# A change to a kernel

A Trainium2 kernel in raw Bass. Each change is traced through the code before it is run; then its result is given, and at the end why.

## The inputs

From the reference program:

~~~python
kernel_name = 'mk_adaln_ffn_d2_seqx_r4_59dd1c'
~~~

The reference program's inputs, by name, type and shape:

~~~text
x: float32 [8, 256, 512]
itok_Bx257_0_4111: int32 [8, 257]
itok_B_37_3939: int32 [8]
itok_B_0_6: int32 [8]
L0_cond_Wq: float32 [512, 512]
L0_cond_Wk: float32 [256, 512]
L0_cond_Wv: float32 [256, 512]
L0_cond_Wo: float32 [512, 512]
L0_cond_q_norm_scale: float32 [64]
L0_cond_k_norm_scale: float32 [64]
L0_cond_k_blocks: float32 [4112, 4, 16, 64]
L0_cond_v_blocks: float32 [4112, 4, 16, 64]
L0_ffn_gate_w: float32 [8, 512]
L0_ffn_W: float32 [512, 512]
L0_ffn_atoms: float32 [64, 4096]
L0_ffn_expert_atom_weights: float32 [8, 64]
L0_ffn_importance: float32 [8, 4096]
L0_ffn_mask_idx: int32 [4096]
L1_cond_W: float32 [512, 512]
L1_cond_A: float32 [8, 16, 512]
L1_cond_Bm: float32 [8, 512, 16]
L1_cond_scalings: float32 [8]
L1_ffn_gate_w: float32 [512, 8]
L1_ffn_fc1_w: float32 [8, 512, 512]
L1_ffn_fc1_b: float32 [8, 512]
L1_ffn_fc2_w: float32 [8, 512, 512]
L1_ffn_fc2_b: float32 [8, 512]
L1_ffn_alpha: float32 [8]
~~~

## The kernel

This version passes the check below. Parts that the changes do not touch are left out, as marked.

~~~python
import numpy as np
import concourse.bass as bass
from concourse import mybir
from contextlib import ExitStack
F32 = mybir.dt.float32
BF16 = mybir.dt.bfloat16
I32 = mybir.dt.int32
ALU = mybir.AluOpType
ACT = mybir.ActivationFunctionType
AX = mybir.AxisListType.X
P = 128
NB, T, D = 8, 256, 512
N = NB * T
NT = N // P
KC = D // P
NH, NG, HD = 8, 4, 64
# ... lines 17 to 26 left out
RMS_EPS = 1e-6
THETA = 10000.0
NE = 8
NS = 4096
ST = NS // P
NTILE = (2 * N + NE * (P - 1)) // P
PAIRS = (NTILE + 1) // 2
BOTH, LAST = (0, 1), tuple(range(NTILE - 2 * (PAIRS - 1)))
# ... lines 35 to 42 left out
KD = NG * HD
HEADS = (0, 2, 1, 3, 4, 6, 5, 7)
def words(region, off, dims, dt=F32, parts=P):
    n = int(np.prod(dims))
    a = region[0:parts, off:off + n]
    if dt != F32:
        a = a.bitcast(dt)
    if len(dims) == 1:
        return a
    names = "abcd"[:len(dims)]
    return a.rearrange(f"p ({' '.join(names)}) -> p {' '.join(names)}",
                       **{c: int(d) for c, d in zip(names[1:], dims[1:])})
def program(nc, d):
    ctx = ExitStack()
    with ctx:
        def sb(name, shape, dt=F32):
            return ctx.enter_context(nc.sbuf_tensor(name, shape, dt))
# ... lines 60 to 64 left out
        R2 = sb("R2", [P, 16384])
# ... lines 66 to 68 left out
        wq = words(R1, 2048, [KC, D])
        tabq_a = words(R1, 4096, [NT, HD])
        tabq_b = words(R1, 5120, [NT, HD])
        rq_a = words(R1, 6144, [D])
        rq_b = words(R1, 6656, [D])
        sq_q = [words(R2, 5120 + D // 2 * s, [D // 2], BF16) for s in range(2)]
        xq = words(R1, 7168, [KC, 2 * P])
        eq_all = words(R1, 8192, [ST, P])
        mask_bc = words(R1, 12288, [NS], I32)
        table_bc = words(R3, 0, [BLK + NB * NBLK + 24], I32)
        hits = words(R3, 2112, [NC, 3, NB * SW])
        jrow_i = words(R3, 6500, [NJ], I32)
# ... lines 81 to 85 left out
        tile_ii = words(R3, 7700, [NTILE], I32)
        raw_wo = words(R4, 0, [KC, D])
        raw_w1 = words(R4, 2048, [KC, D])
# ... lines 89 to 98 stand in the diff
        ang2 = words(R2, 9472, [NT, HD // 2])
        xt = [words(region, base, [KC, 4 * P]) for region, base in ((R2, 10752), (R1, 8192), (R1, 10240))]
        kv_out = [words(R2, base, [D]) for base in (12800, 13312, 4096, 4608)]
# ... lines 102 to 108 stand in the diff
        q_in = words(R2, 2048, [2, D])
        q_t = [words(R2, 3072 + 1024 * s, [4, T]) for s in range(2)]
        msk_s = [words(R2, 12800 + KW * s, [KW]) for s in range(4)]
        prob = [words(R2, 5888 + KW * s, [KW]) for s in range(4)]
        prob_t = [words(R2, base, [4, NJ // P - 1, P]) for base in (7424, 14336)]
        mask = words(R2, 8960, [2, KW])
        beyond = words(R2, 9728, [NJ])
        o_t = [words(R2, base, [KC, P]) for base in (10240, 15872)]
        stage = [words(R2, 10752 + 1024 * s, [1024]) for s in range(2)]
# ... lines 118 to 128 left out
        fc1 = words(R2, 0, [KC, NE, D])
# ... lines 130 to 157 left out
        first = sb("first", [P, NB])
# ... lines 159 to 166 left out
        gains = sb("gains", [P, 2, HD])
        inv_f = sb("inv_f", [P, HD // 2])
# ... lines 169 to 177 left out
        old_idx = sb("old_idx", [P, 2 * NB], I32)
        new_idx = sb("new_idx", [P, NC * NB], I32)
        ms_i = sb("ms_i", [P, ST], I32)
        ms_f = sb("ms_f", [P, ST])
        cell_i = sb("cell_i", [P, ST], I32)
        cell_j = sb("cell_j", [P, ST], I32)
        cell_f = sb("cell_f", [P, ST])
        dup = sb("dup", [P, ST])
# ... lines 186 to 194 stand in the diff
        nw_t = sb("nw_t", [P, 16])
        q_scale = sb("q_scale", [P, 2, 16])
        nmx = sb("nmx", [P, 16])
        sums = sb("sums", [P, 16])
# ... lines 199 to 204 stand in the diff
        chosen_e = sb("chosen_e", [P, 2, 2, NE])
        t3 = dup[:].rearrange("p (c t e) -> p c t e", c=2, t=2)
        rr = sb("rr", [P, 2, 2])
# ... lines 208 to 218 left out
        tok_i = sb("tok_i", [P, 2], I32)
# ... lines 220 to 222 left out
        nti = sb("nti", [P, NE], I32)
        ntf = [sb(f"ntf{i}", [P, NE]) for i in range(4)]
        slot_f = sb("slot_f", [P, 2, 2])
        slot_i = sb("slot_i", [P, 2, NT], I32)
        ex_c = sb("ex_c", [P, NTILE, NE])
        ex_f = sb("ex_f", [P, NTILE])
        ex_i = sb("ex_i", [P, NTILE], I32)
        ex_r = edge[:].rearrange("p a b c -> p (a b c)")[:, 0:2 * PAIRS]
        row_i = sb("row_i", [P, NTILE], I32)
        tile_io = sb("tile_io", [P, NTILE])
        ps = ctx.enter_context(nc.psum_tensor("ps", [P, 8, 512], F32))
# ... lines 234 to 240 left out
            if len(dims) == 1:
                return a
            return a.rearrange("p (a b) -> p a b", b=int(dims[-1]))
# ... lines 244 to 250 stand in the diff
        for name in ("mstage kvd kvc "
                     "l_in l_tx l_xt l_mm l_ye l_st k_in k_tx k_xt k_w k_m1 k_hg k_m2 k_ye k_yb k_st "
                     "c_in c_x1 c_tx c_xt c_xa c_xe c_h c_x2 c_g c_st").split():
            S2[name] = sem2(name)
        S4 = {name: [sem(f"{name}_{i}") for i in range(4)] for name in ("x_in", "p1k")}
# ... lines 256 to 262 stand in the diff
                "after": ("h2", "rt")}
        NO, NF, NM, NL = (len(USES[k]) for k in ("open", "first", "mid", "last"))
        def uses(B):
            kind = "open" if B < 0 else "first" if B == 0 else "mid" if B < NB - 1 else "last" if B < NB else "after"
            base = 0 if B < 0 else NO if B == 0 else NO + NF + NM * (min(B, NB - 1) - 1) + (NL if B == NB else 0)
            return {x: base + n for n, x in enumerate(USES[kind])}
# ... lines 269 to 279 left out
        def _(sp):
# ... lines 281 to 288 left out
            for dst, src in (
# ... lines 290 to 294 left out
                sp.dma_start(dst, src).then_inc(S["p0_dma"], 16)
            sp.dma_start(imp, d["imp_t"].rearrange("(p t) e -> p t e", t=ST)).then_inc(S["imp_d"], 16)
# ... lines 297 to 300 left out
            def load_q(b):
                sp.dma_start(xq, xt_v[:, :, 2 * b:2 * b + 2, :]).then_inc(S["xq"], 16)
            sp.wait_ge(S4["x_in"][2], 16)
            sp.dma_start(wq, d["wqkv_t"].rearrange(chunked, p=P)[:, :, 0:D]).then_inc(S["w_q"], 16)
            sp.wait_ge(S["kv_mm"], 4)
            load_x(3)
            for x in range(2):
                sp.dma_start(atoms[64 * x:64 * x + 64, :], d["atoms"][:, NS // 2 * x:NS // 2 * (x + 1)]).then_inc(S["atoms_d"], 16)
# ... lines 309 to 316 left out
            for t in range(NT):
                sp.wait_ge(S["p1o"], t + 1)
# ... lines 319 to 326 left out
            for k in range(KC):
                for x in range(2):
# ... lines 329 to 335 stand in the diff
            sp.dma_start(d["m_buf"][CELLS:CELLS + P, :], zero[:, 0:NE]).then_inc(S["zdone"], 16)
            for b in range(NB):
                if b + 2 < NB:
                    sp.wait_ge(S["bk"], uses(b)["p1"] + 1)
                    load_q(b + 2)
                if b == 5:
                    sp.wait_ge(S["mscat"], 16 * ST)
                    for m in range(2):
                        fetch_m(m)
                sp.wait_ge(S["s_pv"], 4 * b + 2)
# ... lines 346 to 350 left out
                for m in range(2, 6) if b == 5 else range(6, 10) if b == 6 else ():
                    sp.wait_ge(S["m_done"], m - 1)
                    fetch_m(m)
            for m in range(10, 16):
                sp.wait_ge(S["m_done"], m - 1)
# ... lines 356 to 411 left out
        def _(po):
            po.iota(iot[:, 0:32], [[1, 32]], base=0, channel_multiplier=0)
            po.iota(iot[:, 32:33], [[0, 1]], base=0, channel_multiplier=1)
            po.iota(tile_ii, [[1, NTILE]], base=0, channel_multiplier=0)
            po.iota(jrow_i, [[1, NJ]], base=-WIN, channel_multiplier=0)
# ... lines 417 to 420 left out
            po.affine_select(out=ident[:], in_=ident[:], compare_op=ALU.not_equal, fill=1.0, base=0,
# ... lines 422 to 430 left out
            po.affine_select(out=tri[:], in_=tri[:], compare_op=ALU.is_gt, fill=0.0, base=0,
                             pattern=[[1, P]], channel_multiplier=-1)
            po.affine_select(out=band[:], in_=band[:], compare_op=ALU.is_gt, fill=1.0, base=0,
                             pattern=[[1, KW]], channel_multiplier=-1)
            po.drain()
            po.affine_select(out=band[:], in_=band[:], compare_op=ALU.is_ge, fill=1.0, base=WIN,
# ... lines 437 to 442 stand in the diff
            po.dma_start(gate0[:], d["gate0_t"].rearrange(chunked, p=P)).then_inc(S["raw_dma"], 16)
            po.dma_start(gate1[:], d["gate1"].rearrange(chunked, p=P)).then_inc(S["raw_dma"], 16)
# ... lines 445 to 447 left out
            def old_rows(b):
                for c in range(2):
                    col = c * NB + b
                    po.indirect_dma_start(out=kv[b % 2][:, c, :], out_offset=None, in_=d["kv_pool"],
                                          in_offset=bass.IndirectOffsetOnAxis(ap=old_idx[:, col:col + 1], axis=0)
                                          ).then_inc(S2["kvc"][b % 2], 16)
            def new_rows(b):
                po.wait_ge(S["idx_n"], 1 if b < 2 else 2 if b < 5 else 3)
                for c in (2, 3):
                    col = c * NB + b
                    po.indirect_dma_start(out=kv[b % 2][:, c, :], out_offset=None, in_=d["new_kv"],
                                          in_offset=bass.IndirectOffsetOnAxis(ap=new_idx[:, col:col + 1], axis=0)
# ... lines 460 to 478 stand in the diff
                po.wait_ge(S2["kvc"][b % 2], 32 * (b // 2 + 1))
                for c in range(2):
# ... lines 481 to 488 left out
            def cells(t):
                if t:
                    po.wait_ge(S["mscat"], 16 * t)
                po.indirect_dma_start(out=d["m_buf"],
# ... lines 493 to 506 stand in the diff
            scales(1)
            po.wait_ge(S["cell_ok"], 1)
            po.wait_ge(S["zdone"], 16 * 9)
            for b in range(1, NB):
# ... lines 511 to 514 left out
                if b + 1 < NB:
                    po.wait_ge(S["s_pv"], 4 * b)
                    old_rows(b + 1)
# ... lines 518 to 521 left out
                elif add:
# ... lines 523 to 572 left out
        def _(pe):
            def chunks(out, lhs, rhs, first=True, last=True):
                for k in range(KC):
                    m = pe.matmul(out, lhs(k), rhs(k), start=(k == 0 and first), stop=(k == KC - 1 and last))
                return m
            def turn4(out, src):
                for k in range(KC):
                    m = pe.transpose(out[:, k * P:(k + 1) * P], src[:, k * P:(k + 1) * P], ident[:])
# ... lines 581 to 583 left out
            for t in range(NT):
                if t % 4 == 0:
                    pe.wait_ge(S4["x_in"][t // 4], 16)
                wait(pe, S["kv_nr"], t - 7)
                chunks(ps[:, t % 8, :], lambda k: xt[t // 4 % 3][:, k, t % 4 * P:(t % 4 + 1) * P], lambda k: wkv[:, k, :]).then_inc(S["kv_mm"], 1)
            bk, bc = S["bk"], S["bc"]
            def turn_k4(out, s, p):
# ... lines 591 to 600 stand in the diff
                wait(pe, bc, at[f"q{qt}"])
                turn4(ps[:, 0, :], q_in[:, qt, :]).then_inc(bk, 1)
            def turn_k(at, p, s):
                wait(pe, bc, at[f"k{p}"])
                turn_k4(ps[:, 0, :], s, p).then_inc(bk, 1)
            def dots(B, j, s):
                wait(pe, S["s_mx"], 16 * B + 2 * j - 2)
                for u in (2 * j, 2 * j + 1):
                    qt, h = u // NH, HEADS[u % NH]
                    g = h // 2
                    base, p, jj = 64 * (g % 2), g // 2, (g // 2) * 2 + h % 2
                    pe.matmul(ps[:, 2 + u % 4, 0:KW], q_t[s][base:base + 64, jj, qt * P:(qt + 1) * P],
                              k_t[s][base:base + 64, p, qt * P:qt * P + KW], start=True, stop=True).then_inc(S["s_dot"], 1)
            def turn_p(B, u):
                wait(pe, S["s_sc"], 16 * B + u + 1)
                wait(pe, S["s_pe"], 16 * B + u - 1)
                for c in range(3):
                    m = pe.transpose(ps[:, 6 + u % 2, c * P:(c + 1) * P], prob[u % 4][:, c * P:(c + 1) * P], ident[:])
                m.then_inc(S["s_pt"], 1)
            def mix(B, m, s):
                qt = m // 2
# ... lines 622 to 627 stand in the diff
                        n = pe.matmul(ps[HD * x:HD * (x + 1), 1, KC // 2 * P * (m % 2):KC // 2 * P * (m % 2 + 1)].rearrange("p (i q) -> p i q", q=P),
                                      kv[s][:, qt + c, g * HD:(g + 1) * HD], prob_t[m % 2][:, x::2, c, :], start=(c == 0), stop=(c == 2))
                n.then_inc(S["s_pv"], 1)
            def half(x, b):
                lo, hi = (0, D // 2) if x[0] == "a" else (D // 2, DG)
                return chunks(ps[:, b, 0:hi - lo], lambda k: o_t[int(x[1]) % 2][:, k, :], lambda k: w_o[:, k, lo:hi])
            def project(at, x, outs):
# ... lines 635 to 640 stand in the diff
                wait(pe, bc, at["ct"])
                for t in range(ST):
                    m = pe.matmul(ps[:, 0, t * (NE + 1):(t + 1) * (NE + 1)], eq_all[:, t, :], wgt[:, t, :], start=True, stop=True)
                m.then_inc(bk, 1)
            def count(at, n):
                wait(pe, S["r_sel"], n)
                wait(pe, bc, at["rt"])
                sel = selb16[:].rearrange("p t e -> p (t e)")
                pe.matmul(ps[:, 0, 0:2 * NE], tri[:], sel, start=True, stop=True)
                pe.matmul(ps[:, 0, 2 * NE:4 * NE], ones[:], sel, start=True, stop=True).then_inc(bk, 1)
# ... lines 651 to 661 stand in the diff
                        turn_q(at, 2 * B + 1)
                    if j == 2 and not last:
                        project_q(at, 2 * B + 2)
                    if j == 4 and not last:
                        project_q(at, 2 * B + 3)
                    if j == 4 and last:
                        project(at, "h1", 2 * B)
                    if j == 6 and not last:
                        turn_q(at, 2 * B + 2)
                    if j == 7 and not last:
                        turn_k(at, 1, 1 - s)
                    if j == 7 and last:
                        count(at, B)
                    for u in (2 * j - 2, 2 * j - 1):
                        if u >= 0 or not first:
                            turn_p(B if u >= 0 else B - 1, u % 16)
                    if j == 1 and not first:
# ... lines 679 to 681 left out
                    if j == 1 and not first:
                        project(at, "h0", 2 * B - 1)
                    if j == 3 and not first:
# ... lines 685 to 687 left out
                    if j == 5 and first:
                        cell_sums(at)
                    if j == 6 and not last:
                        pe.wait_ge(S2["kvd"][1 - s], 64 * ((B + 1) // 2 + 1))
                        turn_k(at, 0, 1 - s)
                    if j == 7 and mid:
                        count(at, B)
                    if j == 7 and last:
                        project(at, "a2", 2 * B + 1)
            opening = uses(-1)
# ... lines 698 to 705 stand in the diff
                    chunks(ps[HD * x:HD * (x + 1), 1, k * NE:(k + 1) * NE], lambda o: raw_wo[:, o, col:col + HD], lambda o: gate0[:, o, :])
                chunks(ps[:, 1, 64 + k * NE:64 + (k + 1) * NE], lambda o: raw_w1[:, o, k * P:(k + 1) * P],
                       lambda o: gate1[:, o, :])
# ... lines 709 to 730 stand in the diff
                turn_p(NB - 1, u)
            project(at, "h2", 2 * NB - 1)
            mix(NB - 1, 3, 1)
            pe.wait_ge(S["s_ot"], 2 * NB)
            half("h1", 2).then_inc(S["e_in"], 1)
            half("a1", 3).then_inc(S["e_in"], 1)
            count(at, NB)
            pe.wait_ge(S["r_ok"], 1)
            pe.wait_ge(S["m_done"], 16)
# ... lines 740 to 743 left out
            def layer0(i, now, after):
                es = [pe.value_load(ex_i[0:1, bass.ds(2 * i + s, 1)], min_val=0, max_val=NE - 1) for s in now]
                for s in now:
                    pe.wait_ge(S2["l_xt"][s], i + 1)
                    wait(pe, S2["l_ye"][s], i)
                    chunks(ps[:, 2 + s, :], lambda k: xs_t[s][:, k, :], lambda k: m_w[:, k, es[s], :]
# ... lines 750 to 770 left out
            def linear(i, first, more):
                for s in range(2):
# ... lines 773 to 776 left out
                    chunks(ps[:, 2 + s, 0:P], lambda k: lora_a[:, k, :], lambda k: x1_t[s][:, k, :]).then_inc(S2["c_xa"][s], 1)
# ... lines 778 to 802 left out
            def layer1(i, now, after):
# ... lines 804 to 814 left out
                for s in now:
                    pe.wait_ge(S2["k_hg"][s], i + 1)
                    wait(pe, S2["k_yb"][s], i)
                    chunks(ps[:, 6 + s, :], lambda k: h_t[s][:, k, :], lambda k: fc2[:, k, es[s], :]
# ... lines 819 to 821 left out
            with pe.Fori(0, PAIRS - 2) as i:
                layer1(i, BOTH, BOTH)
            layer1(PAIRS - 2, BOTH, LAST)
            layer1(PAIRS - 1, LAST, ())
        @block.scalar
        def _(ac):
# ... lines 828 to 834 left out
            ac.activation(eaw[:, 0:64], eaw[:, 0:64], ACT.Exp, bias=eaw_s[:, 0:1], accum_out=eaw_s[:, 1:2])
            ac.wait_ge(S["mark_in"], 1)
            ac.activation(mark_w[:, 0:1], mark_w[:, 0:1], ACT.Exp).then_inc(S["mark_ok"], 1)
            ac.wait_ge(S["imp_d"], 16)
            ac.activation(imp.rearrange("p a b -> p (a b)"), imp.rearrange("p a b -> p (a b)"), ACT.Sigmoid
# ... lines 840 to 873 stand in the diff
                                     ACT.Copy)
# ... lines 875 to 887 stand in the diff
            def expo(B, u):
                wait(ac, S["s_mx"], 16 * B + u + 1)
                wait(ac, S["s_pt"], 16 * B + u - 3)
                ac.activation(prob[u % 4], msk_s[u % 4], ACT.Exp, bias=nmx[:, u:u + 1], scale=-1.0,
                              accum_out=sums[:, u:u + 1]).then_inc(S["s_exp"], 1)
            def evac(B, u):
                wait(ac, S["s_pt"], 16 * B + u + 1)
                wait(ac, S["s_pv"], 4 * B + u // 4 - 1)
                ac.activation(prob_t[u // 4 % 2][:, u % 4].rearrange(flat), ps[:, 6 + u % 2, 0:KW], ACT.Copy).then_inc(S["s_pe"], 1)
            def q_out(at, qt, s):
                out_of(at[f"q{qt}"], q_t[s][:, :, qt * P:(qt + 1) * P])
            def k_out(at, p, s):
                out_of(at[f"k{p}"], k_t[s][:, p, :])
            def o_out(B, qt, read):
                wait(ac, bk, read)
                wait(ac, S["s_pv"], 4 * B + 2 * qt + 2)
                copy_bank(1, o_t[qt].rearrange(flat)).then_inc(S["s_ot"], 1)
            def period(B, s, mid, first, last):
                at = uses(B)
                for j in range(NH):
                    if j == 1:
                        q_out(at, 1, s)
                    if j == 2 and not first:
                        o_out(B - 1, 1, uses(B - 1)["h1"] + 1 if B > 1 else 0)
                    if j == 4 and not first:
                        row_low(at, "a1", 2 * B - 1)
                    if j == 6:
                        o_out(B, 0, at["h0"] + 1 if not first else 0)
                    if j == 6 and not last:
                        q_out(at, 0, 1 - s)
                    if j == 7 and not last:
                        k_out(at, 1, 1 - s)
                    for u in (2 * j, 2 * j + 1):
                        expo(B, u)
                    if j == 0 and not first:
                        row_low(at, "a0", 2 * B - 2)
                    if j == 2 and not last:
                        squares_q(at, 2 * B + 2)
                    if j == 4 and not last:
                        squares_q(at, 2 * B + 3)
                    if j == 6 and not last:
                        k_out(at, 0, 1 - s)
                    for u in (2 * j - 2, 2 * j - 1):
                        if u >= 0 or not first:
# ... lines 932 to 946 stand in the diff
            o_out(NB - 1, 1, uses(NB - 1)["h1"] + 1)
            ac.wait_ge(S["e_lg"], 1)
            ac.activation(a_rows[:, NT - 1, D // 2:D], ps[:, 2, 0:D // 2], ACT.Copy).then_inc(S["e_row"], 1)
            ac.wait_ge(S["e_in"], 2)
            ac.activation(a_rows[:, NT - 1, 0:D // 2], ps[:, 3, 0:D // 2], ACT.Copy).then_inc(S["e_row"], 1)
            zero_ends(ac, 1, range(NE // 2, NE))
            ac.wait_ge(S["xs_sc"], 32 * NT)
            ac.wait_ge(S["m_done"], 16)
            ac.wait_ge(S["r_ok"], 1)
            fc1_v = d["fc1"].rearrange("e (k p) n -> p k e n", p=P)
            def load_fc(dst, src, m, signal):
                k, e = m // 2, slice(NE // 2 * (m % 2), NE // 2 * (m % 2 + 1))
                ac.dma_start(dst[:, k, e], src[:, k, e]).then_inc(signal, 16)
            def layer0(i, slots=BOTH):
                for s in slots:
                    ac.wait_ge(S2["l_tx"][s], i + 1)
                    wait(ac, S2["l_mm"][s], i)
                    ac.activation(xs_t[s].rearrange(flat), ps[:, s, :], ACT.Copy).then_inc(S2["l_xt"][s], 1)
                ac.wait_ge(S["l_f"], i + 1)
                ac.activation(ew[:], ew_in[:], ACT.Exp).then_inc(S["l_ex"], 1)
            for i in range(2 * KC):
                layer0(i)
                load_fc(fc1, fc1_v, i, S["fc1_d"])
                if i == 0:
                    ac.activation(w1_t[:, :, D:DG], w1_g[:], ACT.Copy).then_inc(S["w1_ok"], 1)
# ... lines 972 to 980 left out
            def turned(i, s):
                ac.wait_ge(S2["c_tx"][s], i + 1)
                wait(ac, S2["c_h"][s], i)
                ac.activation(x1_t[s].rearrange(flat), ps[:, s, :], ACT.Copy).then_inc(S2["c_xt"][s], 1)
            def x2_out(i, s):
# ... lines 986 to 991 left out
                ac.activation(lg[:, s, :], ps[:, 6 + s, D // 2:DG - D // 2], ACT.Copy).then_inc(S2["c_x2"][s], 1)
# ... lines 993 to 1021 left out
            def weights(i, s):
                e = ac.value_load(ex_i[0:1, bass.ds(2 * i + s, 1)], min_val=0, max_val=NE - 1)
                wait(ac, S2["k_m1"][s], i)
                ac.activation(fc1_s[s], fc1[:, :, e, :], ACT.Copy).then_inc(S2["k_w"][s], 1)
# ... lines 1026 to 1042 left out
        def _(ve):
            TT, TS, CP = ve.tensor_tensor, ve.tensor_scalar, ve.tensor_copy
# ... lines 1045 to 1075 left out
            TS(mark_w[:, 0:1], part[:, 0:1], 1.25, -1.25 * (P - 1) / 2, ALU.mult, ALU.add).then_inc(S["mark_in"], 1)
# ... lines 1077 to 1102 left out
            def tables(w, a, b):
                for h in range(2):
                    TT(a[:, :, h * hh:(h + 1) * hh], cos_t, gains[:, w, h * hh:(h + 1) * hh].unsqueeze(1).broadcast_to([P, NT, hh]), ALU.mult)
                TT(b[:, :, 0:hh], sin_t, gains[:, w, hh:HD].unsqueeze(1).broadcast_to([P, NT, hh]), ALU.mult)
                TT(b[:, :, hh:HD], sin_t, gains[:, w, 0:hh].unsqueeze(1).broadcast_to([P, NT, hh]), ALU.mult)
                ve.drain()
                TS(b[:, :, 0:hh], b[:, :, 0:hh], -1.0, None, ALU.mult)
                ve.drain()
# ... lines 1111 to 1118 left out
            def index_work():
# ... lines 1120 to 1170 left out
                ve.drain().then_inc(S["idx_ok"], 1)
                yield
                for b0, b1 in ((0, 2), (2, 5), (5, 8)):
# ... lines 1174 to 1184 left out
                    for c in range(NC):
                        for x, sl in ((0, 0), (1, SW - 1)):
                            hx = hv[:, c].rearrange("p b (w s) -> p b w s", s=SW)[:, :, :, sl]
# ... lines 1188 to 1201 left out
                    TT(best[:, 0:2, bs], best[:, 0:2, bs], fidx[:, 0:2, bs], ALU.add)
                    ve.drain()
                    CP(new_idx[:].rearrange("p (c b) -> p c b", b=NB)[:, :, bs], bv)
# ... lines 1205 to 1225 stand in the diff
                TT(ra.rearrange("p (h d) -> p h d", d=HD), src.rearrange("p (h d) -> p h d", d=HD),
                   a[:, t, :].unsqueeze(1).broadcast_to([P, heads, HD]), ALU.mult)
                for y in range(2):
                    last = TT(bv[:, :, y], sv[:, :, 1 - y], b[:, t, y * hh:(y + 1) * hh].unsqueeze(1).broadcast_to([P, heads, hh]), ALU.mult)
                return last
            def rope_k(t):
                x = t % 2
                ve.wait_ge(S["kv_nr"], t + 1)
                rope(nrm[x], rk_a, rk_b, tabk_a, tabk_b, NG, t).then_inc(S["p1r"], 1)
                ve.drain()
                wait(ve, S4["p1k"][t % 4], 16 * (t // 4))
                TT(kv_out[t % 4][:, 0:KD], rk_a, rk_b, ALU.add).then_inc(S["p1o"], 1)
# ... lines 1238 to 1244 stand in the diff
                TT(q_in[:, t % 2, :], rq_a, rq_b, ALU.add).then_inc(S["q_rp"], 1)
                ve.drain()
            def sparse_eq(first, last):
                if first == 0:
                    ve.wait_ge(S["mask_d"], 16)
                for c in range(first, last):
                    t = slice(4 * c, 4 * c + 4)
                    TT(eq_all[:, t], mask_bc.rearrange("p (s t) -> p t s", t=ST)[:, t], ms_f[:, t].unsqueeze(2).broadcast_to([P, 4, P]),
# ... lines 1253 to 1282 stand in the diff
                sums_v = ps[:, 0, 0:ST * (NE + 1)].rearrange("p (t e) -> p t e", e=NE + 1)
                CP(tot[:], sums_v[:, :, 0:NE])
                TS(dup[:], sums_v[:, :, NE], mark_w[:, 1:2], None, ALU.is_ge).then_inc(S["bc"], 1)
# ... lines 1286 to 1297 left out
            bk, bc = S["bk"], S["bc"]
# ... lines 1299 to 1306 left out
            def tops(B, j):
                if j == 0:
                    ve.wait_ge(S["q_nw"], B + 1)
                    ve.memset(junk_a[:, 0:1], 0.0)
                wait(ve, S["s_dot"], 16 * B + 2 * j + 2)
                ve.memset(junk[:, j:j + 1], 0.0)
                if 16 * B + 2 * j - 2 > 0:
                    wait(ve, S["s_exp"], 16 * B + 2 * j - 2)
                    ve.memset(junk[:, 8 + j:9 + j], 0.0)
                for u in (2 * j, 2 * j + 1):
                    ve.tensor_tensor_reduce(out=msk_s[u % 4], in0=ps[:, 2 + u % 4, 0:KW], in1=mask[:, u // NH, :],
                                            scale=q_scale[:, B % 2, u:u + 1], scalar=3e38, op0=ALU.add, op1=ALU.min,
                                            accum_out=nmx[:, u:u + 1]).then_inc(S["s_mx"], 1)
            def scale(B, j):
                v = 2 * j
                wait(ve, S["s_exp"], 16 * B + v + 2)
                ve.reciprocal(rsum[:, v % NH:v % NH + 2], sums[:, v:v + 2])
                ve.drain()
                for u in (v, v + 1):
                    TS(prob[u % 4], prob[u % 4], rsum[:, u % NH:u % NH + 1], None, ALU.mult).then_inc(S["s_sc"], 1)
            def row_high(at, x, t, half):
                wait(ve, bk, at[x] + 1)
                CP(a_rows[:, t, D // 2:D], ps[:, 0, 0:D // 2])
                TS(lg[:, half, :], ps[:, 0, D // 2:DG - D // 2], 50.0, -50.0, ALU.min, ALU.max).then_inc(bc, 1)
            def add_cells():
                for m in range(16):
                    k, r = KC - 1 - m // 4, P * (m % 4)
                    for q in range(2):
# ... lines 1335 to 1342 left out
                        if q == 1:
                            add.then_inc(S["m_done"], 1)
# ... lines 1345 to 1349 left out
            def choose(layer):
                ve.drain()
                src = lg
                for c in range(2):
# ... lines 1354 to 1367 left out
                    if c == 0:
# ... lines 1369 to 1372 left out
                        src = t2
# ... lines 1374 to 1410 left out
            def place0(at, t):
                wait(ve, bk, at["rt"] + 1)
# ... lines 1413 to 1448 left out
            def period(B, s, mid, first, last):
                at = uses(B)
                for j in range(NH):
                    if j or not first:
                        scale(B if j else B - 1, (j - 1) % NH)
                    if j == 2 and not first:
                        row_high(at, "h0", 2 * B - 2, 0)
                    if j == 5 and last:
# ... lines 1457 to 1459 left out
                    if j == 6 and first:
                        move_cells()
# ... lines 1462 to 1467 stand in the diff
                        build_mask(0)
                    if j == 3 and not last:
                        rope_q(2 * B + 2)
                    if j == 5 and not last:
                        rope_q(2 * B + 3)
                    if first and j in (1, 2, 4, 7) or B in (1, 2) and j in (1, 4):
                        next(index)
# ... lines 1475 to 1478 left out
                    if j == (5 if last else 6) and not first:
                        chosen = choose(0)
                        next(chosen)
                    if j == (6 if last else 7) and not first:
                        next(chosen)
                    if j == 7 and not first:
                        for _ in place0(at, 2 * B - 2):
                            pass
                    if j == 7 and last:
                        wait(ve, bk, at["a2"] + 1)
                        CP(a_rows[:, 2 * B, 0:D // 2], ps[:, 0, 0:D // 2]).then_inc(bc, 1)
                    if B == 5 and j >= 3 or B > 5:
                        next(adds, None)
# ... lines 1492 to 1501 left out
            CP(run[:], region0[:])
            for s in range(4):
# ... lines 1504 to 1514 stand in the diff
            row_high(at, "h2", NT - 2, 0)
            ve.wait_ge(S["e_in"], 1)
# ... lines 1517 to 1609 left out
            def turned1(i, slots):
                for s in slots:
                    ve.wait_ge(S2["k_tx"][s], i + 1)
                    wait(ve, S2["k_m1"][s], i)
                    CP(xs_t[s].rearrange(flat), ps[:, s, :]).then_inc(S2["k_xt"][s], 1)
# ... lines 1615 to 1645 left out
def kernel(**inputs):
# ... lines 1647 to 1651 left out
    half = HD // 2
    wq = a["L0_cond_Wq"].reshape(2, 2, 2, HD, D).transpose(0, 2, 1, 3, 4).reshape(NH * HD, D)
# ... lines 1654 to 1700 left out
~~~

## The check

Each version is built for the chip and then run in the instruction-level simulator with its race detector on. The run must end, and the outputs must be finite and agree with the reference within bounds. A version can fail by a data race, a semaphore race, a deadlock, NaN or inf, wrong values, a read of memory that it has not written, or a refusal by the build. The simulator fills memory that was never written with NaN and refuses most reads of bytes that still belong to an earlier tile.

## Change 1, to the kernel above

~~~diff
--- before.py
+++ after.py
@@ -89,10 +89,9 @@
         raw_b = words(R3, 7740, [KC, P])
         atoms = words(R4, KC * DG + 4096, [NS // 2])
         wkv = words(R2, 0, [KC, D])
-        mark_w = words(R2, 5632, [2])
         tabk_a = words(R2, 5888, [NT, HD])
         tabk_b = words(R2, 6912, [NT, HD])
-        imp = words(R2, 7936, [ST, NE])
+        imp = words(R2, 5632, [ST, NE])
         wgt = words(R2, 15872, [ST, NE + 1])
         eaw = words(R2, 8480, [P], F32, NE)
         ang = words(R2, 8960, [NT, HD // 2])
@@ -102,7 +101,7 @@
         rk_a = words(R2, 13824, [KD])
         rk_b = words(R2, 14080, [KD])
         nrm = [words(R2, 14336 + KD * s, [KD]) for s in range(2)]
-        sq = [words(R2, 14848 + KD * s, [KD]) for s in range(2)]
+        sq = [words(R2, base, [KD]) for base in (14848, 15104, 5120, 5376)]
         sin_t = words(R2, 15360, [NT, HD // 2])
         cos_t = words(R2, 15872, [NT, HD // 2])
         k_t = [words(R2, 1024 * s, [2, NJ]) for s in range(2)]
@@ -186,9 +185,8 @@
         eaw_s = sb("eaw_s", [NE, 4])
         eaw_t = sb("eaw_t", [P, NE])
         tot = sb("tot", [P, ST, NE])
-        ss = sb("ss", [P, 2, NG])
-        rstd = sb("rstd", [P, 2, NG])
-        root = sb("root", [P, 2, NG])
+        ss = sb("ss", [P, 4, NG])
+        rstd = sb("rstd", [P, 4, NG])
         ssq = sb("ssq", [P, 16])
         nw_x = sb("nw_x", [P, 16])
         nw_y = sb("nw_y", [P, 16])
@@ -199,6 +197,7 @@
         rsum = sb("rsum", [P, NH])
         junk = sb("junk", [P, 16])
         junk_a = sb("junk_a", [P, 4])
+        mark_w = junk_a[:, 2:4]
         lg = sb("lg", [P, 2, NE])
         t1 = sb("t1", [P, 2, NE])
         t2 = sb("t2", [P, 2, NE])
@@ -244,7 +243,7 @@
         S = {}
         for name in ("rope_d gain_d p0_dma table_d imp_d mask_d atoms_d w_kv w_q raw_dma consts zero_ok rope_in rope_r idx_ok idx_n eaw_in imp_s eaw_ok mark_in mark_ok "
                      "delta wgt_ok eqa cell_ok pre_w pre_c b1_p zdone r_end zrows mscat bk bc e_in e_lg e_row "
-                     "s_dot s_mx s_exp s_sc s_pt s_pe s_pv s_ot m_done att_w kv_mm kv_sq kv_nr rec rst root ssd p1r p1o q_ss q_nw q_rp xq "
+                     "s_dot s_mx s_exp s_sc s_pt s_pe s_pv s_ot m_done att_w kv_mm kv_sq kv_nr rst p1r p1o o_p1 o_k o_kc q_ss q_nw q_rp xq "
                      "r_sel r_slot r_ok l_f l_ex l_mt k_mt r_l r_lexp acc_z xs_sc x2_sc w5 w1_ok b1_d b2_d fc1_d fc2_d c_rt c_rtc").split():
             S[name] = sem(name)
         S2 = {}
@@ -256,7 +255,7 @@
         def wait(eng, semaphore, value):
             if not isinstance(value, int) or value > 0:
                 eng.wait_ge(semaphore, value)
-        USES = {"open": ("p0", "p1", "q0", "k0", "k1"),
+        USES = {"open": ("p0", "q0"),
                 "first": ("q1", "p0", "p1", "ct", "q0", "k0", "k1"),
                 "mid": ("a0", "q1", "h0", "p0", "a1", "p1", "h1", "q0", "k0", "k1", "rt"),
                 "last": ("a0", "q1", "h0", "a1", "h1", "rt", "a2"),
@@ -329,7 +328,7 @@
                     row = HD * (4 * (k // 2) + 2 * x + k % 2)
                     sp.dma_start(w_o[HD * x:HD * (x + 1), k, 0:D], d["wo_t"][row:row + HD, :]).then_inc(S["att_w"], 16)
             sp.dma_start(w0_t, d["w0_t"].rearrange(chunked, p=P)).then_inc(S["att_w"], 16)
-            sp.wait_ge(S["bk"], uses(-1)["p1"] + 1)
+            sp.wait_ge(S["o_p1"], 1)
             load_q(1)
             for n in range(4, 8):
                 zero_cells(n)
@@ -437,6 +436,31 @@
                              pattern=[[-1, KW]], channel_multiplier=1)
             po.drain().then_inc(S["consts"], 1)
             chunked = "(k p) n -> p k n"
+            def inverse_roots(src, out, k):
+                x, y, t = nw_x[:, 0:k], nw_y[:, 0:k], nw_t[:, 0:k]
+                po.tensor_scalar(x, src, 1.0 / HD, RMS_EPS, ALU.mult, ALU.add)
+                po.drain()
+                po.tensor_scalar(y.bitcast(I32), x.bitcast(I32), -0.5, 1597463007.0, ALU.mult, ALU.add)
+                po.drain()
+                for n in range(3):
+                    po.tensor_tensor(t, y, y, ALU.mult)
+                    po.drain()
+                    po.tensor_tensor(t, t, x, ALU.mult)
+                    po.drain()
+                    po.tensor_scalar(t, t, -0.5, 1.5, ALU.mult, ALU.add)
+                    po.drain()
+                    po.tensor_tensor(out if n == 2 else y, y, t, ALU.mult)
+                    if n < 2:
+                        po.drain()
+            def key_roots(n):
+                r = slice(2 * (n % 2), 2 * (n % 2) + 2)
+                flat = "p a b -> p (a b)"
+                po.wait_ge(S["kv_sq"], 2 * n + 2)
+                wait(po, S["kv_nr"], 2 * n - 2)
+                inverse_roots(ss[:, r].rearrange(flat), rstd[:, r].rearrange(flat), 2 * NG)
+                po.drain().then_inc(S["rst"], 2)
+            for n in range(2):
+                key_roots(n)
             po.wait_ge(S["w_kv"], 16)
             for g in range(3):
                 po.wait_ge(S4["x_in"][g], 16)
@@ -460,19 +484,8 @@
                                           ).then_inc(S2["kvd"][b % 2], 16)
             def scales(b):
                 po.wait_ge(S["q_ss"], 2 * b + 2)
-                po.tensor_scalar(nw_x[:], ssq[:], 1.0 / HD, RMS_EPS, ALU.mult, ALU.add)
+                inverse_roots(ssq[:], nw_y[:], 16)
                 po.drain()
-                po.tensor_scalar(nw_y[:].bitcast(I32), nw_x[:].bitcast(I32), -0.5, 1597463007.0, ALU.mult, ALU.add)
-                po.drain()
-                for n in range(3):
-                    po.tensor_tensor(nw_t[:], nw_y[:], nw_y[:], ALU.mult)
-                    po.drain()
-                    po.tensor_tensor(nw_t[:], nw_t[:], nw_x[:], ALU.mult)
-                    po.drain()
-                    po.tensor_scalar(nw_t[:], nw_t[:], -0.5, 1.5, ALU.mult, ALU.add)
-                    po.drain()
-                    po.tensor_tensor(nw_y[:], nw_y[:], nw_t[:], ALU.mult)
-                    po.drain()
                 po.tensor_scalar(q_scale[:, b % 2, :], nw_y[:], -SCALE, None, ALU.mult)
                 po.drain().then_inc(S["q_nw"], 1)
             def over_rows(b):
@@ -493,14 +506,17 @@
                                       out_offset=bass.IndirectOffsetOnAxis(ap=cell_i[:, t:t + 1], axis=0),
                                       in_=tot[:, t, :], in_offset=None, compute_op=ALU.add
                                       ).then_inc(S["mscat"], 16)
-            po.wait_ge(S["idx_ok"], 1)
-            old_rows(0)
+            for n in range(2, NT // 2):
+                key_roots(n)
+                if n == 5:
+                    po.wait_ge(S["idx_ok"], 1)
+                    old_rows(0)
             for s in range(4):
                 po.wait_ge(S4["p1k"][s], 16 * (NT // 4))
             new_rows(0)
             over_rows(0)
             scales(0)
-            po.wait_ge(S["delta"], 1)
+            po.wait_ge(S["delta"], 2)
             old_rows(1)
             new_rows(1)
             over_rows(1)
@@ -591,10 +607,12 @@
                 for c in range(NC):
                     m = pe.transpose(out[:, c * P:(c + 1) * P], kv[s][:, c, p * P:(p + 1) * P], ident[:])
                 return m
+            def queries(t, b):
+                pe.wait_ge(S["xq"], 16 * (t // 2) + 16)
+                return chunks(ps[:, b, :], lambda k: xq[:, k, t % 2 * P:(t % 2 + 1) * P], lambda k: wq[:, k, :])
             def project_q(at, t):
-                pe.wait_ge(S["xq"], 16 * (t // 2) + 16)
                 wait(pe, bc, at[f"p{t % 2}"])
-                chunks(ps[:, 0, :], lambda k: xq[:, k, t % 2 * P:(t % 2 + 1) * P], lambda k: wq[:, k, :]).then_inc(bk, 1)
+                queries(t, 0).then_inc(bk, 1)
             def turn_q(at, t):
                 qt = t % 2
                 pe.wait_ge(S["q_rp"], t + 1)
@@ -622,6 +640,8 @@
                 wait(pe, S["s_pe"], 16 * B + 4 * m + 4)
                 if m % 2 == 0:
                     wait(pe, S["s_ot"], 2 * B + qt)
+                if B == 0 and m == 0:
+                    pe.wait_ge(S["wgt_ok"], 1)
                 for c in range(3):
                     for x in range(2):
                         g = NG + 2 * (m % 2) + x
@@ -635,6 +655,16 @@
                 wait(pe, S["s_ot"], outs)
                 wait(pe, bc, at[x])
                 half(x, 0).then_inc(bk, 1)
+            at_v = atoms.rearrange("a (p t) -> a t p", t=ST)
+            def cell_deltas(x):
+                if x == 0:
+                    pe.wait_ge(S["pre_c"], 1)
+                    pe.wait_ge(S["atoms_d"], 32)
+                for t in range(ST // 2 * x, ST // 2 * (x + 1)):
+                    for y in range(2):
+                        m = pe.matmul(ps[64 * y:64 * y + 64, 1, t * NE:(t + 1) * NE], at_v[64 * y:64 * y + 64, t, :],
+                                      eaw_t[64 * y:64 * y + 64, :], start=True, stop=True)
+                m.then_inc(S["delta"], 1)
             def cell_sums(at):
                 pe.wait_ge(S["wgt_ok"], 1)
                 pe.wait_ge(S["eqa"], ST // 4)
@@ -651,11 +681,19 @@
             def period(B, s, mid, first, last):
                 at = uses(B)
                 for j in range(NH):
-                    if j == 0:
-                        wait(pe, bc, uses(B - 1)["k1"] + 1)
+                    if j == 0 and first:
+                        pe.wait_ge(bc, uses(-1)["q0"] + 1)
+                        pe.wait_ge(S["o_kc"], 2)
+                        pe.wait_ge(S["q_rp"], 2)
+                    elif j == 0:
+                        pe.wait_ge(bc, uses(B - 1)["k1"] + 1)
+                        if B == 1:
+                            pe.wait_ge(S["att_w"], 16 * (2 * KC + 1))
                     if j == NH // 2:
                         pe.wait_ge(bc, at["q1"] + 1)
                     dots(B, j, s)
+                    if j < 2 and first:
+                        cell_deltas(j)
                     if j == 0 and not first:
                         project(at, "a0", 2 * B - 1)
                     if j == 1:
@@ -698,8 +736,9 @@
             pe.wait_ge(S["w_q"], 16)
             pe.wait_ge(S["kv_nr"], NT - 7)
             project_q(opening, 0)
+            pe.wait_ge(S["kv_nr"], NT - 5)
+            queries(1, 2).then_inc(S["o_p1"], 1)
             pe.wait_ge(S["raw_dma"], 16 * 5)
-            pe.wait_ge(S["kv_nr"], NT - 6)
             for k in range(KC):
                 for x in range(2):
                     col = HD * (4 * (k // 2) + 2 * x + k % 2)
@@ -709,22 +748,11 @@
             chunks(ps[:, 1, 128:128 + NE], lambda o: raw_b[:, o, :], lambda o: gate1[:, o, :])
             pe.wait_ge(S["eaw_ok"], 1)
             pe.transpose(ps[:, 1, 192:192 + NE], eaw, ident[0:NE, 0:NE]).then_inc(S["pre_w"], 1)
-            project_q(opening, 1)
-            pe.wait_ge(S["pre_c"], 1)
-            pe.wait_ge(S["atoms_d"], 32)
+            turn_q(opening, 0)
             pe.wait_ge(S["kv_nr"], NT)
-            at_v = atoms.rearrange("a (p t) -> a t p", t=ST)
-            for t in range(ST):
-                for x in range(2):
-                    m = pe.matmul(ps[64 * x:64 * x + 64, 6 + x, t * NE:(t + 1) * NE], at_v[64 * x:64 * x + 64, t, :],
-                                  eaw_t[64 * x:64 * x + 64, :], start=True, stop=True)
-            m.then_inc(S["delta"], 1)
-            turn_q(opening, 0)
             pe.wait_ge(S2["kvd"][0], 64)
             for p in range(2):
-                turn_k(opening, p, 0)
-            pe.wait_ge(S["wgt_ok"], 1)
-            pe.wait_ge(S["att_w"], 16 * (2 * KC + 1))
+                turn_k4(ps[:, 3 + p, :], 0, p).then_inc(S["o_k"], 1)
             periods(pe, period)
             at = uses(NB)
             for u in (14, 15):
@@ -840,34 +868,26 @@
                           ).then_inc(S["imp_s"], 1)
             flat = "p a b -> p (a b)"
             def squares(t):
-                x = t % 2
                 ac.wait_ge(S["kv_mm"], t + 1)
-                wait(ac, S["ssd"], t - 1)
+                wait(ac, S["rst"], 2 * (t // 2) - 2)
                 for h in range(NG):
-                    c = ac.activation(sq[x][:, h * HD:(h + 1) * HD], ps[:, t % 8, h * HD:(h + 1) * HD], ACT.Square, accum_out=ss[:, x, h:h + 1])
+                    c = ac.activation(sq[t % 4][:, h * HD:(h + 1) * HD], ps[:, t % 8, h * HD:(h + 1) * HD], ACT.Square, accum_out=ss[:, t % 4, h:h + 1])
                 c.then_inc(S["kv_sq"], 1)
-            def roots(n, xs):
-                ac.wait_ge(S["rec"], n + 1)
-                ac.activation(root[:, xs, :].rearrange(flat), rstd[:, xs, :].rearrange(flat), ACT.Sqrt
-                              ).then_inc(S["root"], 1)
             def scaled(t):
-                x = t % 2
-                ac.wait_ge(S["rst"], t + 1)
+                ac.wait_ge(S["rst"], 2 * (t // 2) + 2)
                 wait(ac, S["p1r"], t - 1)
                 for h in range(NG):
-                    ac.activation(nrm[x][:, h * HD:(h + 1) * HD], ps[:, t % 8, h * HD:(h + 1) * HD], ACT.Copy, scale=rstd[:, x, h:h + 1])
+                    ac.activation(nrm[t % 2][:, h * HD:(h + 1) * HD], ps[:, t % 8, h * HD:(h + 1) * HD], ACT.Copy, scale=rstd[:, t % 4, h:h + 1])
                 wait(ac, S4["p1k"][t % 4], 16 * (t // 4))
                 ac.activation(kv_out[t % 4][:, KD:D], ps[:, t % 8, KD:D], ACT.Copy).then_inc(S["kv_nr"], 1)
-            for n in range(NT // 2 - 1):
-                for x in range(2):
-                    squares(2 * n + x)
-                roots(n, slice(0, 2))
-                for x in range(2):
-                    scaled(2 * n + x)
-            for x in range(2):
-                squares(NT - 2 + x)
-                roots(NT // 2 - 1 + x, slice(x, x + 1))
-                scaled(NT - 2 + x)
+            for t in range(2):
+                squares(t)
+            for n in range(NT // 2):
+                for t in (2 * n + 2, 2 * n + 3):
+                    if t < NT:
+                        squares(t)
+                for t in (2 * n, 2 * n + 1):
+                    scaled(t)
             bk, bc = S["bk"], S["bc"]
             def copy_bank(b, dst):
                 return ac.activation(dst, ps[:, b, :] if len(dst.shape) == 2 else ps[:, b, :].rearrange("p (a b) -> p a b", b=P),
@@ -875,13 +895,15 @@
             def out_of(use, dst):
                 wait(ac, bk, use + 1)
                 copy_bank(0, dst).then_inc(bc, 1)
-            def squares_q(at, t):
+            def squares_of(t, b):
                 wait(ac, S["q_nw"], t // 2)
-                wait(ac, bk, at[f"p{t % 2}"] + 1)
                 for h in range(NH):
-                    c = ac.activation(sq_q[t % 2][:, h * HD:(h + 1) * HD], ps[:, 0, h * HD:(h + 1) * HD], ACT.Square,
+                    c = ac.activation(sq_q[t % 2][:, h * HD:(h + 1) * HD], ps[:, b, h * HD:(h + 1) * HD], ACT.Square,
                                       accum_out=ssq[:, t % 2 * NH + h:t % 2 * NH + h + 1])
                 c.then_inc(S["q_ss"], 1)
+            def squares_q(at, t):
+                ac.wait_ge(bk, at[f"p{t % 2}"] + 1)
+                squares_of(t, 0)
             def row_low(at, x, t):
                 wait(ac, bk, at[x] + 1)
                 ac.activation(a_rows[:, t, 0:D // 2], ps[:, 0, 0:D // 2], ACT.Copy).then_inc(bc, 1)
@@ -932,15 +954,17 @@
                             evac(B if u >= 0 else B - 1, u % 16)
             opening = uses(-1)
             squares_q(opening, 0)
+            ac.wait_ge(S["o_p1"], 1)
+            squares_of(1, 2)
             ac.wait_ge(S["pre_w"], 1)
             ac.activation(w_o[:, :, D:DG], ps[:, 1, 0:KC * NE].rearrange("p (a b) -> p a b", b=NE), ACT.Copy)
             ac.activation(w1_g[:].rearrange("p a b -> p (a b)"), ps[:, 1, 64:64 + KC * NE], ACT.Copy)
             ac.activation(eaw_t[:], ps[:, 1, 192:192 + NE], ACT.Copy)
             ac.activation(lora_b[:, D:DG], ps[:, 1, 128:128 + NE], ACT.Copy).then_inc(S["pre_c"], 1)
-            squares_q(opening, 1)
             q_out(opening, 0, 0)
             for p in range(2):
-                k_out(opening, p, 0)
+                ac.wait_ge(S["o_k"], p + 1)
+                copy_bank(3 + p, k_t[0][:, p, :]).then_inc(S["o_kc"], 1)
             periods(ac, period)
             evac(NB - 1, 14)
             evac(NB - 1, 15)
@@ -1205,21 +1229,6 @@
                     ve.drain().then_inc(S["idx_n"], 1)
                     yield
             flat = "p a b -> p (a b)"
-            def sums_k(n, first, xs):
-                ve.wait_ge(S["kv_sq"], first + xs[-1] + 1)
-                sl = slice(xs[0], xs[-1] + 1)
-                TS(ss[:, sl], ss[:, sl], 1.0 / HD, RMS_EPS, ALU.mult, ALU.add)
-                ve.drain()
-                ve.reciprocal(rstd[:, sl], ss[:, sl]).then_inc(S["rec"], 1)
-                ve.wait_ge(S["root"], n + 1)
-                TT(rstd[:, sl], root[:, sl], root[:, sl], ALU.mult)
-                ve.drain()
-                TT(rstd[:, sl], rstd[:, sl], ss[:, sl], ALU.mult)
-                ve.drain().then_inc(S["ssd"], len(xs))
-                TS(rstd[:, sl], rstd[:, sl], -0.5, 1.5, ALU.mult, ALU.add)
-                ve.drain()
-                TT(rstd[:, sl], rstd[:, sl], root[:, sl], ALU.mult)
-                ve.drain().then_inc(S["rst"], len(xs))
             def rope(src, ra, rb_, a, b, heads, t):
                 sv = src.rearrange("p (h x d) -> p h x d", x=2, d=hh)
                 bv = rb_.rearrange("p (h x d) -> p h x d", x=2, d=hh)
@@ -1238,7 +1247,9 @@
                 ve.drain()
             def rope_q(t):
                 ve.wait_ge(S["q_ss"], t + 1)
-                rope(ps[:, 0, :], rq_a, rq_b, tabq_a, tabq_b, NH, t).then_inc(S["bc"], 1)
+                last = rope(ps[:, 2 if t == 1 else 0, :], rq_a, rq_b, tabq_a, tabq_b, NH, t)
+                if t != 1:
+                    last.then_inc(S["bc"], 1)
                 ve.drain()
                 if t > 1:
                     ve.wait_ge(S["bk"], uses(t // 2 - 1 - (1 - t % 2))[f"q{t % 2}"] + 1)
@@ -1253,30 +1264,25 @@
                        ALU.is_equal).then_inc(S["eqa"], 1)
             index = index_work()
             next(index)
-            sums_k(0, 0, BOTH)
-            for n in range(NT // 2 - 1):
-                if n < 6:
-                    next(index)
-                if n == 6:
-                    tables(0, tabq_a, tabq_b)
-                if n + 1 < NT // 2 - 1:
-                    sums_k(n + 1, 2 * n + 2, BOTH)
-                else:
-                    sums_k(n + 1, NT - 2, (0,))
+            for n in range(NT // 2):
                 for x in range(2):
                     rope_k(2 * n + x)
-            sums_k(NT // 2, NT - 2, (1,))
-            for x in range(2):
-                rope_k(NT - 2 + x)
-            next(index)
+                if n in (0, 1, 2, 3, 4):
+                    next(index)
+                if n in (2, 4):
+                    next(index)
+                if n == 5:
+                    tables(0, tabq_a, tabq_b)
+                if n == 6:
+                    sparse_eq(0, 4)
             def cell_weights():
                 ve.wait_ge(S["mark_ok"], 1)
                 CP(wgt[:, :, NE], mark_w[:, 0:1].broadcast_to([P, ST]))
                 TS(mark_w[:, 1:2], mark_w[:, 0:1], 1.8, None, ALU.mult)
-                ve.wait_ge(S["delta"], 1)
+                ve.wait_ge(S["delta"], 2)
                 for x in range(2):
                     half = slice(64 * x, 64 * x + 64)
-                    TT(wgt[half, :, 0:NE], ps[half, 6 + x, 0:ST * NE].rearrange("p (t e) -> p t e", e=NE), imp[half], ALU.mult)
+                    TT(wgt[half, :, 0:NE], ps[half, 1, 0:ST * NE].rearrange("p (t e) -> p t e", e=NE), imp[half], ALU.mult)
                 ve.drain().then_inc(S["wgt_ok"], 1)
             def move_cells():
                 ve.wait_ge(S["bk"], uses(0)["ct"] + 1)
@@ -1462,6 +1468,8 @@
                     tops(B, j)
                     if j == 0:
                         build_mask(1)
+                    if j == 1 and first:
+                        cell_weights()
                     if j == 2 and not last:
                         outside(B + 1)
                     if j == 4 and not last:
@@ -1504,11 +1512,10 @@
                 ve.wait_ge(S4["p1k"][s], 16 * (NT // 4))
                 ve.memset(junk[:, 6 + s:7 + s], 0.0)
             rope_q(0)
-            sparse_eq(0, 8)
             rope_q(1)
             outside(0)
             build_mask(0)
-            cell_weights()
+            sparse_eq(4, 8)
             periods(ve, period)
             at = uses(NB)
             scale(NB - 1, NH - 1)
~~~

### Trace

1. Hunks in order.
 - `mark_w` moves from R2 5632 to `junk_a[:, 2:4]`. `imp` moves from R2 7936 to 5632.
 - `sq` has four slots (14848, 15104, 5120, 5376). `ss` and `rstd` have four slots. `root` goes.
 - Semaphores: `rec root ssd` out, `o_p1 o_k o_kc` in. `USES["open"]` becomes `("p0","q0")`.
 - SP: `load_q(1)` waits on `o_p1`.
 - Pool: `inverse_roots`, `key_roots`; `old_rows(0)` after `key_roots(5)`; `delta` 2.
 - PE: `queries`, `cell_deltas` into bank 1, opening query 1 into bank 2, keys into banks 3 and 4, `att_w` wait moved to B=1.
 - ACT: new key loop, `squares_of`, key copies.
 - VE: `sums_k` removed, `index`, `tables` and `sparse_eq` moved, `cell_weights` in period 0 at j=1, reading bank 1.

2. Space in R2. `imp` has 32*8 = 256 words, 5632..5888. `sq_q` ends at 5632 and `tabk_a` and `prob` start at 5888, so it fits exactly. Its longer life (to period 0, j=1) would have met `prob_t[0]` (7424..8960) at the old place; the new place avoids that. `sq[2]` and `sq[3]` cover 5120..5632, the bytes of `sq_q`. Both are ACT scratch, and `scaled(14)` waits `rst` 16, which follows `kv_sq` 16, so all `squares` have completed before `squares_q`. No live bytes are shared.

3. `mark_w` in `junk_a`. Its first write is `TS(mark_w[:, 0:1], part...)`, then ACT after `mark_in`, then VE after `mark_ok`. The printed memset is `junk_a[:, 0:1]`, other bytes. Uses of columns 2 and 3 in omitted lines cannot be seen.

4. Key pipeline. Does a four-slot ring get overwritten early? `squares(t)` waits `rst` >= 2*(t//2)-2.
 - t=2,3: 0. t=4: 2, so `key_roots(0)` has read slots 0 and 1. t=15: 12, so pair 5 (slots 2, 3) has been read.
 - `key_roots(n)` waits `kv_sq` 2n+2 and `kv_nr` 2n-2: n=2 needs 2, so `scaled(0)` and `scaled(1)` have read `rstd` slots 0 and 1; n=7 needs 12, so t=10,11 are done.
 - `scaled(t)` waits `rst` 2*(t//2)+2, and `p1r` t-1 for `nrm[t % 2]`.
 `drain().then_inc(rst, 2)` gives 16 in all. Every slot is guarded both ways.

5. Arithmetic. `inverse_roots` on 8 columns forms x = ss/64 + eps, the bit-trick seed and three Newton steps, with drains between dependent operations. The last step writes `out`; `key_roots` drains after it, and so does `scales`. For `scales`, `out` is `nw_y`, in place as before. All operands are SBUF, legal on GpSimd. The result is 1/sqrt, which `scaled` uses as `scale`.

6. Could Pool, ACT and PE block one another? At n, ACT needs `kv_mm` 2n+4; PE's t=2n+3 needs `kv_nr` 2n-4, while 2n are done. `key_roots(0)` and `(1)` precede Pool's `w_kv` and `x_in` waits, which ACT's and SP's loads meet. After `key_roots(5)` Pool waits `idx_ok`. VE formerly took 8 `next(index)` before the opening queries; now it takes 1+5+2 = 8, all by n=4, after `rope_k(9)`. That needs only `key_roots(4)`. `idx_ok` precedes `idx_n` 1, which the opening already needed within those 8. No cycle.

7. `sparse_eq(0, 4)` at n=6 writes R1 8192..10240, the bytes of `xt[1]`, read by PE for t=4..7. VE has waited `kv_nr` 14 in `rope_k(13)`, so those matmuls are finished. `sparse_eq(4, 8)` writes `xt[2]` bytes (t=8..11), later still. The `mask_d` DMA's issue point is omitted.

8. `bk` and `bc`. Opening: `project_q` bk 1, `rope_q(0)` bc 1, `turn_q` (bc>=1) bk 2, `q_out` bc 2. `NO`=2, so in period 0 q1=2, p0=3, p1=4, ct=5. Period 0 waits bc 2; `turn_q(at, 1)` waits bc 2 and gives bk 3. `rope_q(1)` no longer increments `bc`, matching the dropped use. `rope_q(2)` waits `uses(-1)["q0"]`+1 = 2. The counts agree and each increment is serial.

9. Opening banks. Bank 0: last key tile t=8, `kv_nr` 9 awaited. Bank 2: t=10, `kv_nr` 11. Bank 1: t=9, covered by 11. Banks 3 and 4: `kv_nr` 16. Bank 2's readers: ACT squares, then VE after `q_ss` 2. `dots(0,0)` writes banks 2 and 3 after `q_rp` 2 and `o_kc` 2, and the `q_rp` increment follows VE's drain. `load_q(1)` waits `o_p1`, after both query matmuls, which complete in order. `att_w` comes before the first `project` (B=1, "a0").

10. Bank 1 in period 0. `cell_deltas(0)` waits `pre_c`, so ACT's copies are done. VE waits `delta` 2, reads, drains, then `wgt_ok`. `mix(0, 0)` waits `wgt_ok` before overwriting. `wgt` (15872..16160) shares bytes with `o_t[1]`, whose first write waits `s_pv` 4. PE issues that mix after `cell_sums`, since the deferred mixes run in the next period. VE at j=1 needs only `dots(0, 1)` and the deltas, neither behind VE's later work. Pool waits `delta` 2 after `scales(0)`, so `q_nw` 1 is already given.

11. The old deltas went to banks `6 + x`; now both halves go to bank 1. Does that collide? For y=0 operands start at partition 0 and the output at 0; for y=1 both at 64. These are different row tiles, and the Trainium skill's PSUM page quotes AWS that different row tiles may not access one PSUM bank at once. The same page measures the collision per bank and 32-partition quadrant; its clean runs on different quadrants of one bank are of two different engines. Outputs 0-63 and 64-127 share no quadrant, and the bits cleared by `start` are also per quadrant. On the rule by quadrant it likely closes; on the quoted bank rule it remains a risk.

12. Weighing. Ring counts, `bk`/`bc` counts, region sharing and progress all close on printed lines. The riskiest new access is the pair of row tiles writing bank 1 in `cell_deltas`, closed by the disjoint halves `64 * y:64 * y + 64`; next is VE's read of it, closed by `delta` 2 and by `wgt_ok` before `mix`. The forecast is a pass, with a bank conflict as the main alternative.

Verdict before the run: it passes the check (chance of passing: 69 in 100).

### Result

The version passed the check. It also gave the right result on a Trainium2 chip.

## Why change 1 passed

A near version failed with a data race:

~~~text
RaceCondition: Single-core race (core 0)
WRITE(R2) without proper synchronization with prior op READ(R2) which is DVE instruction #222, but this WRITE is only synchronized with DVE instructions through #219.
Prior Instruction I-7073 : DVE TensorTensor wait:S[delta]>=2 out=[dt.float32@R2_set+15872:[[16384, 64], [9, 32], [1, 8]]] in=[dt.float32@ps_set+512:[[4096, 64], [1, 256]], dt.float32@R2_set+7936:[[16384, 64], [1, 256]]] op=AluOpType.mult 
Current Instruction I-4872 : ACT Activation wait:S[s_pt]>=2 out=[dt.float32@R2_set+7808:[[16384, 128], [1, 384]]] in=[dt.float32@ps_set+3584:[[4096, 128], [1, 384]], 0, 1, 0] func=ActivationFunctionType.Copy  update:S[s_pe]++1
~~~

From that version to this one:

~~~diff
--- before.py
+++ after.py
@@ -90,8 +90,7 @@
         atoms = words(R4, KC * DG + 4096, [NS // 2])
         wkv = words(R2, 0, [KC, D])
-        mark_w = words(R2, 5632, [2])
         tabk_a = words(R2, 5888, [NT, HD])
         tabk_b = words(R2, 6912, [NT, HD])
-        imp = words(R2, 7936, [ST, NE])
+        imp = words(R2, 5632, [ST, NE])
         wgt = words(R2, 15872, [ST, NE + 1])
         eaw = words(R2, 8480, [P], F32, NE)
@@ -199,4 +198,5 @@
         junk = sb("junk", [P, 16])
         junk_a = sb("junk_a", [P, 4])
+        mark_w = junk_a[:, 2:4]
         lg = sb("lg", [P, 2, NE])
         t1 = sb("t1", [P, 2, NE])
~~~

The place most easily broken is the delayed life of `imp`. `cell_weights()` now runs in period 0 at j=1 and reads `imp[half]` there. In the same period ACT fills `prob_t[0]` (R2 7424 to 8960) through `evac`.

The line that keeps it right is `imp = words(R2, 5632, [ST, NE])`: 32*8 = 256 words, ending at 5888, below `prob` and above `sq_q`. The near version left `imp` at 7936. Its message shows the ACT Copy for u=1 writing 384 words from 7808 to 8192, which covers all of 7936 to 8192. The read is the DVE `TensorTensor` waiting `delta` >= 2.

ACT's write waits `s_pt` >= 2, which rests on `scale(0, 0)` on VE. Earlier in ACT's own order `expo(0, 3)` waits `s_mx` >= 4, which `tops(0, 1)` on VE gives. Both precede `cell_weights()` in program order, so nothing orders the write after the read; the message says it is synchronized only through #219.

The old kernel held `imp` at 7936 safely because `cell_weights()` ran before `periods(ve, period)`. The new place was occupied by `mark_w`, so `mark_w = junk_a[:, 2:4]` had to move as well.

The deciding rule, that a write must be ordered after an earlier read of the same bytes by another engine, comes from the message. The simulator's pass says nothing of the chip; the separate chip run gave the right result.

The trace in hindsight. The forecast was right. Step 2 decided it: the old place "would have met `prob_t[0]` (7424..8960)", exactly the near version's fault, which the passing version does not have.

Step 10 is false in "VE at j=1 needs only `dots(0, 1)` and the deltas": `scale(0, 0)` also waits `s_exp` 2, and `cell_weights()` waits `mark_ok` 1. Neither makes a cycle.

Steps 3, 6 and 7 rested partly on left-out lines: other uses of `junk_a`, the yields of `index_work`, the issue of the `mask_d` DMA. Step 11's doubt, row tiles at 0 and 64 writing bank 1, is settled for this kernel by the right chip result.

To carry over. When a change moves a read later, into a phase that reuses a region, compare its operands' byte ranges with each buffer written in that phase, and check whether the writer's wait covers that read or only an earlier instruction on the reading engine.
